# A change to a kernel

A Trainium2 kernel in raw Bass. Each change is traced through the code before it is run; then its result is given, and at the end why.

## The inputs

From the reference program:

~~~python
kernel_name = 'mk_decoder_postln_d1_seqx_r8_41d2c4'
~~~

The reference program's inputs, by name, type and shape:

~~~text
x: float32 [32, 64, 512]
ctx_4096: float32 [32, 64, 512]
L0_attn_Wq: float32 [512, 4096]
L0_attn_Wk: float32 [512, 1024]
L0_attn_Wv: float32 [512, 1024]
L0_attn_Wo: float32 [4096, 512]
L0_attn_bo: float32 [512]
L0_xattn_Wq: float32 [64, 64]
L0_xattn_bq: float32 [64]
L0_xattn_Wk: float32 [64, 64]
L0_xattn_bk: float32 [64]
L0_xattn_Wv: float32 [64, 64]
L0_xattn_bv: float32 [64]
L0_xattn_Wo: float32 [64, 64]
L0_xattn_bo: float32 [64]
L0_ffn_weight: float32 [512, 512]
L0_ffn_bias: float32 [512]
L0_ffn_gate_w: float32 [8, 512]
L0_ffn_in_channel_scale: float32 [8, 512]
L0_ffn_out_channel_scale: float32 [8, 512]
~~~

## The kernel

This version passes the check below. Parts that the changes do not touch are left out, as marked.

~~~python
from contextlib import ExitStack
import concourse.bass as bass
import numpy as np
from concourse import mybir
ALU = mybir.AluOpType
ACT = mybir.ActivationFunctionType
AX_X = mybir.AxisListType.X
F32 = mybir.dt.float32
F32R = mybir.dt.float32r
P = 128
BANK = 512
B, T, C = 32, 64, 512
TOKENS = B * T
G, REP, D = 8, 4, 128
KT = C // P
CHUNK = 512
CHUNKS = TOKENS // CHUNK
PAIRS = CHUNK // P
TILES = TOKENS // P
GCOLS = (REP + 2) * D
XH, LH = 8, 64
E = 8
PART = 32
PARTS = 3 * PART
EPS = 1e-5
ATTN_SCALE = float(D) ** -0.5
CROSS_SCALE = float(LH) ** -0.5
MASKED = -1e38
PROJ_TILES = REP + 2
ROPE_TILES = REP + 1
COS, SIN, MASK, IDENT, CONSTS = 0, T, 2 * T, 3 * T, 3 * T + P
BANK_PROJ, BANK_SCORE, BANK_TURN, BANK_ACC = 0, 2, 4, 6
(BANK_K, BANK_DIAG, _, BANK_IN, BANK_V, BANK_OUT, BANK_X2, BANK_MIX,
 BANK_SIGN, BANK_LOGIT, BANK_Q, BANK_CROSS, BANK_XS, _, BANK_ROUTE) = (k % 8 for k in range(15))
def decoder_layer(nc, x, ctx, wqkv, wo, attn_bo, consts, x_wq, x_bq, x_wk, x_bk, x_wv, x_bv,
                  x_wo, x_bo, f_w, f_bias, f_gate, f_in, f_out, out):
    outer = ExitStack()
    with outer:
        def sem(name):
            return outer.enter_context(nc.semaphore(name))
        def sb(stack, name, shape, dt=F32):
            return stack.enter_context(nc.sbuf_tensor(name, shape, dt))
        ps = outer.enter_context(nc.psum_tensor("ps", [P, 8, BANK], F32))
        resid = sb(outer, "resid", [P, TILES, C])
        const = sb(outer, "const", [P, CONSTS])
        cos, sin = const[:, COS:COS + T], const[:, SIN:SIN + T]
        causal, ident = const[:, MASK:MASK + T], const[:, IDENT:IDENT + P]
        blocks = sb(outer, "blocks", [P, 4, P])
        bo_row = blocks[:, :, :].rearrange("p a b -> p (a b)")
        bias_rows = sb(outer, "bias_rows", [P, 2, P])
        bias_cols = sb(outer, "bias_cols", [P, 2])
        one = ExitStack()
        x_high = sb(one, "x_high", [P, KT, TOKENS], F32R)
        x_low = sb(one, "x_low", [P, KT, TOKENS], F32R)
        w_high = sb(one, "w_high", [P, KT, GCOLS], F32R)
        w_low = sb(one, "w_low", [P, KT, GCOLS], F32R)
        wo_high = sb(one, "wo_high", [P, REP, C], F32R)
        wo_low = sb(one, "wo_low", [P, REP, C], F32R)
        stage = sb(one, "stage", [P, KT, GCOLS])
        q_rot = sb(one, "q_rot", [P, 2, 8, 2, T])
        k_rot = sb(one, "k_rot", [P, CHUNK])
        by_cos = sb(one, "by_cos", [P, 2, CHUNK])
        swapped = sb(one, "swapped", [P, 2, CHUNK])
        prob = sb(one, "prob", [P, 16, T])
        pt_high = sb(one, "pt_high", [P, PAIRS, 2, 2 * P], F32R)
        pt_low = sb(one, "pt_low", [P, PAIRS, 2, 2 * P], F32R)
        v_turn = sb(one, "v_turn", [P, CHUNK])
        v_high = sb(one, "v_high", [P, PAIRS, D], F32R)
        v_low = sb(one, "v_low", [P, PAIRS, D], F32R)
        o_high = sb(one, "o_high", [P, 2, REP, P], F32R)
        o_low = sb(one, "o_low", [P, 2, REP, P], F32R)
        row_max = sb(one, "row_max", [P, 16])
        row_sum = sb(one, "row_sum", [P, 16])
        row_inv = sb(one, "row_inv", [P, 16])
        stage_wo = stage[:, :, :].rearrange("p a b -> p (a b)")[:, 0:REP * C].rearrange("p (a b) -> p a b", a=REP)
        one.close()
        two = outer
        ctx_t = sb(two, "ctx_t", [P, 2, C])
        x1 = sb(two, "x1", [P, C])
        x2 = sb(two, "x2", [P, 2, C])
        x2_biased = sb(two, "x2_biased", [P, 2, C])
        x2_turn = sb(two, "x2_turn", [P, 2, KT, P])
        xq_turn = sb(two, "xq_turn", [P, KT, P])
        xk_turn = sb(two, "xk_turn", [P, KT, P])
        xv = sb(two, "xv", [P, 2, C])
        xprob = sb(two, "xprob", [P, XH, LH])
        xdiag = sb(two, "xdiag", [P, XH, P])
        xdiag_turn = sb(two, "xdiag_turn", [P, XH, P])
        xmix = sb(two, "xmix", [P, C])
        xsum2 = sb(two, "xsum2", [P, C])
        u = sb(two, "u", [P, KT, P])
        u_high = sb(two, "u_high", [P, KT, P], F32R)
# ... lines 93 to 100 left out
        gate_w = sb(two, "gate_w", [P, KT, E])
        scales_raw = sb(two, "scales_raw", [PARTS, 2, C])
        scales = sb(two, "scales", [PARTS, 2, C], F32R)
        stats = sb(two, "stats", [P, 3, 6])
        moments = sb(two, "moments", [P, 3, 2])
        var_eps = sb(two, "var_eps", [P, 3])
        rstd = sb(two, "rstd", [P, 3])
        offset = sb(two, "offset", [P, 3])
        minus_mean = sb(two, "minus_mean", [P, 3])
        norm_const = sb(two, "norm_const", [P, 3])
        x_max = sb(two, "x_max", [P, XH])
        x_sum = sb(two, "x_sum", [P, XH])
        x_inv = sb(two, "x_inv", [P, XH])
        r_max = sb(two, "r_max", [P, 1])
        r_exp = sb(two, "r_exp", [P, E])
        r_sum = sb(two, "r_sum", [P, 1])
        r_inv = sb(two, "r_inv", [P, 1])
        routing = sb(two, "routing", [P, PARTS], F32R)
        routing_turn = sb(two, "routing_turn", [PARTS, P], F32R)
        x_loaded = [sem(f"x_loaded{c}") for c in range(CHUNKS)]
        const_loaded, bo_loaded = sem("const_loaded"), sem("bo_loaded")
        wqkv_loaded, wo_loaded = sem("wqkv_loaded"), sem("wo_loaded")
        x_turned, x_high_done, x_low_done = sem("x_turned"), sem("x_high_done"), sem("x_low_done")
        zeroed, biased = sem("zeroed"), sem("biased")
        w_high_done, w_low_done = sem("w_high_done"), sem("w_low_done")
        wo_high_done, wo_low_done = sem("wo_high_done"), sem("wo_low_done")
        projected = sem("projected")
        swap_done, cos_done, sin_done, rotated = sem("swap_done"), sem("cos_done"), sem("sin_done"), sem("rotated")
        scored, masked, max_done, shifted = sem("scored"), sem("masked"), sem("max_done"), sem("shifted")
        exp_done, sum_done, inv_done, normed = sem("exp_done"), sem("sum_done"), sem("inv_done"), sem("normed")
        pt_turned, pt_high_done, pt_low_done = sem("pt_turned"), sem("pt_high_done"), sem("pt_low_done")
        v_copied, v_turned, v_high_done, v_low_done = (
            sem("v_copied"), sem("v_turned"), sem("v_high_done"), sem("v_low_done"))
        mixed, o_high_done, o_low_done = sem("mixed"), sem("o_high_done"), sem("o_low_done")
        out_projected, resid_added = sem("out_projected"), sem("resid_added")
        small_loaded, blocks_loaded, bias_loaded = sem("small_loaded"), sem("blocks_loaded"), sem("bias_loaded")
        ctx_loaded = [sem("ctx_loaded0"), sem("ctx_loaded1")]
        blocks_zeroed, diag_zeroed = sem("blocks_zeroed"), sem("diag_zeroed")
        sign_step = sem("sign_step")
        scales_zeroed, scales_high, scales_ready = sem("scales_zeroed"), sem("scales_high"), sem("scales_ready")
        routed_high = sem("routed_high")
        norm_step = [sem(f"norm_step{k}") for k in (1, 2, 3)]
        var_done = [sem(f"var_done{k}") for k in (1, 2, 3)]
        offset_done = [sem(f"offset_done{k}") for k in (1, 2, 3)]
        rstd_done = [sem(f"rstd_done{k}") for k in (1, 2, 3)]
        x1_done, x1_copied, x2_done, x3_done = sem("x1_done"), sem("x1_copied"), sem("x2_done"), sem("x3_done")
        k_projected, v_projected, q_projected = sem("k_projected"), sem("v_projected"), sem("q_projected")
# ... lines 148 to 164 left out
        ALL = G * CHUNKS
        SMALL, BLOCKS, BIASES = 16 * 9, 16 * 8, 16 * 8
        def over_groups(eng, iteration, finish):
            for c in range(CHUNKS):
                iteration(c, 0, c, c == 0, False)
            with eng.Fori(1, G - 1) as g:
                for c in range(CHUNKS):
                    iteration(g * CHUNKS + c, g, c, False, False)
            for c in range(CHUNKS):
                iteration(ALL - CHUNKS + c, G - 1, c, False, True)
            finish(ALL)
        PEEL, TAIL = 8, 2
        def fixed_step(step, i):
            step(i, i % 2, *(0 <= i - k < TILES for k in range(-1, 6)))
        def over_tiles(eng, step):
            for i in range(2, PEEL):
                fixed_step(step, i)
            with eng.Fori(0, (TILES - TAIL - PEEL) // 2) as h:
                for odd in range(2):
                    step(h * 2 + (PEEL + odd), odd, True, True, True, True, True, True, True)
            for i in range(TILES - TAIL, TILES + 5):
                fixed_step(step, i)
        def resid_tile(i):
            return resid[:, i, :] if isinstance(i, int) else \
                resid[:, :, :].rearrange("p i c -> p (i c)")[:, bass.ts(i, C)]
        def score_columns(b, j):
            return (b // 2) * 4 + 2 * j + b % 2
        @block.sync
        def _(sp):
            sp.dma_start(const[:, :], consts).then_inc(const_loaded, 16)
            xt = x.rearrange("(i p) c -> p i c", p=P)
            for c in range(CHUNKS):
                sp.dma_start(resid[:, c * PAIRS:(c + 1) * PAIRS, :],
                             xt[:, c * PAIRS:(c + 1) * PAIRS, :]).then_inc(x_loaded[c], 16)
                if c == 0:
                    sp.dma_start(stage[:, :, :], wqkv[0]).then_inc(wqkv_loaded, 16)
                    sp.dma_start(bo_row, attn_bo.partition_broadcast(P)).then_inc(bo_loaded, 16)
            def load_wo(g):
                sp.wait_ge(w_low_done, g + PROJ_TILES)
                sp.dma_start(stage_wo, wo[g]).then_inc(wo_loaded, 16)
            def load_wqkv(g):
                sp.wait_ge(wo_low_done, g)
                sp.dma_start(stage[:, :, :], wqkv[g]).then_inc(wqkv_loaded, 16)
# ... lines 208 to 227 left out
            def step(i, odd, n, a, b, c, d, e, f):
                if a:
                    if not isinstance(i, int) or i >= 2:
                        sp.wait_ge(v_projected, i - 1)
                    sp.dma_start(ctx_t[:, odd, :], ct[i] if isinstance(i, int) else
                                 ctx[bass.ts(i, P), :]).then_inc(ctx_loaded[odd], 16)
                if not isinstance(i, int) or i >= 6:
                    store(i - 6, odd)
            def store(t, slot):
                sp.wait_ge(x3_done, t + 1)
                sp.dma_start(ot[t] if isinstance(t, int) else out[bass.ts(t, P), :],
                             final[:, slot, :]).then_inc(stored[slot], 16)
# ... lines 240 to 254 left out
        def _(pe):
            mm = nc.tensor.matmul
            pe.wait_ge(const_loaded, 16)
            def turn_x(c):
                pe.wait_ge(x_loaded[c], 16)
                for t in range(c * PAIRS, (c + 1) * PAIRS):
                    if t >= 6:
                        pe.wait_ge(x_low_done, t - 5)
                    for k in range(KT):
                        last = nc.tensor.transpose(ps[:, 2 + t % 6, k * P:(k + 1) * P],
                                                   resid[:, t, k * P:(k + 1) * P], ident)
                    last.then_inc(x_turned, 1)
            def project(j, c):
                acc = ps[:, BANK_PROJ + j % 2, :]
                cols = slice(j * D, (j + 1) * D)
                tok = slice(c * CHUNK, (c + 1) * CHUNK)
                for k in range(KT):
                    mm(acc, w_high[:, k, cols], x_high[:, k, tok], start=(k == 0), stop=False)
                    mm(acc, w_high[:, k, cols], x_low[:, k, tok], start=False, stop=False)
                    last = mm(acc, w_low[:, k, cols], x_high[:, k, tok], start=False, stop=(k == KT - 1))
                last.then_inc(projected, 1)
            def turn_probs(m):
                for h in range(2):
                    pe.wait_ge(normed, 2 * m + h + 1)
                    for q in range(2):
                        for j in range(2):
                            seg = (2 * h + q) * 4 + 2 * j
                            last = nc.tensor.transpose(
                                ps[:, BANK_TURN + h, (2 * q + j) * P:(2 * q + j + 1) * P],
                                prob[:, seg:seg + 2, :].rearrange("p a b -> p (a b)"), ident)
                    last.then_inc(pt_turned, 1)
            def mix(m, r):
                bank = (BANK_ACC, BANK_ACC + 1, BANK_TURN, BANK_TURN + 1)[r]
                pe.wait_ge(pt_low_done, 2 * m + r // 2 + 1)
                pe.wait_ge(v_low_done, m + 1)
                if r == 2:
                    pe.wait_ge(pt_low_done, 2 * m + 1)
                rhs_high = pt_high[:, r, :, :].rearrange("p a b -> p (a b)")
                rhs_low = pt_low[:, r, :, :].rearrange("p a b -> p (a b)")
                mm(ps[:, bank, :], v_high[:, r, :], rhs_high, start=True, stop=False)
                mm(ps[:, bank, :], v_high[:, r, :], rhs_low, start=False, stop=False)
                mm(ps[:, bank, :], v_low[:, r, :], rhs_high, start=False, stop=True).then_inc(mixed, 1)
            def out_project(m, r):
                pe.wait_ge(o_low_done, 4 * m + r + 1)
                if r >= 2:
                    pe.wait_ge(resid_added, 4 * m + r - 1)
                acc = ps[:, BANK_ACC + r % 2, :]
                for h in range(REP):
                    mm(acc, o_high[:, r % 2, h, :], wo_high[:, h, :], start=(h == 0), stop=False)
                    mm(acc, o_high[:, r % 2, h, :], wo_low[:, h, :], start=False, stop=False)
                    last = mm(acc, o_low[:, r % 2, h, :], wo_high[:, h, :], start=False, stop=(h == REP - 1))
                last.then_inc(out_projected, 1)
            def score(n, first):
                pe.wait_ge(rotated, ROPE_TILES * (n + 1))
                if not first:
                    pe.wait_ge(masked, 2 * n)
                for h in range(2):
                    for b in range(4 * h, 4 * h + 4):
                        for j in range(2):
                            col = (score_columns(b, j) % 8) * T
                            last = mm(ps[:, BANK_SCORE + h, col:col + T],
                                      q_rot[:, j, b, :, :].rearrange("p a t -> p (a t)"),
                                      k_rot[:, b * T:(b + 1) * T], start=True, stop=True)
                    last.then_inc(scored, 1)
            def attention_a(m):
                if not isinstance(m, int) or m >= 1:
                    pe.wait_ge(o_low_done, 4 * m)
                turn_probs(m)
            def attention_b(m):
                if not isinstance(m, int) or m >= 1:
                    pe.wait_ge(resid_added, 4 * m)
                for r in range(PAIRS):
                    mix(m, r)
            def iteration(n, g, c, first, last_group):
# ... lines 329 to 331 left out
                for j in range(ROPE_TILES):
                    if j == 0 and not first:
                        pe.wait_ge(v_low_done, n)
                    if j == 1 and not first:
                        pe.wait_ge(v_copied, n)
# ... lines 337 to 340 left out
                    if first and j == 0:
                        pe.wait_ge(x_low_done, PAIRS)
                    if first:
                        pe.wait_ge(w_low_done, j + 1)
# ... lines 345 to 354 left out
                pe.wait_ge(v_copied, n + 1)
                for r in range(PAIRS):
                    last = nc.tensor.transpose(ps[:, BANK_PROJ, r * P:(r + 1) * P],
                                               v_turn[:, r * P:(r + 1) * P], ident)
                last.then_inc(v_turned, 1)
# ... lines 360 to 363 left out
                if not first:
                    if c == 0:
                        pe.wait_ge(wo_low_done, g)
                    if c == 1:
                        pe.wait_ge(wo_low_done, g + 1)
                    for r in range(PAIRS):
                        if r == 3 and last_group and c == CHUNKS - 1:
                            pe.wait_ge(blocks_loaded, BLOCKS)
# ... lines 372 to 375 left out
            def step(i, odd, n, a, b, c, d, e, f):
# ... lines 377 to 379 left out
                if a:
# ... lines 381 to 385 left out
                    else:
                        pe.wait_ge(v_low_done, ALL)
                        pe.wait_ge(o_low_done, 4 * (ALL - 1))
                    for k in range(KT):
                        last = mm(ps[:, BANK_K, k * P:(k + 1) * P], ctx_t[:, odd, k * P:(k + 1) * P],
                                  blocks[:, 1, :], start=True, stop=True)
                    last.then_inc(k_projected, 1)
                if not old and i == 4:
# ... lines 394 to 410 left out
                if e:
                    pe.wait_ge(routing_copied, t4 + 1)
                    pe.wait_ge(sum2_done, min(i - 2, TILES) if not old else i - 2)
                    for k in range(KT):
                        last = mm(ps[:, BANK_IN, k * P:(k + 1) * P], scales[:, 0, k * P:(k + 1) * P],
                                  routing_turn[:, :], start=True, stop=True)
                    last.then_inc(in_scaled, 1)
                if a:
                    if old or i >= 1:
                        pe.wait_ge(x_shifted, i)
                    mm(ps[:, BANK_V, :], blocks[:, 2, :], ctx_t[:, odd, :], start=True, stop=True)\
                        .then_inc(v_projected, 1)
                if e:
                    pe.wait_ge(x_shifted, i if old else min(i, TILES))
                    if old or t4 >= 1:
                        pe.wait_ge(out_scale_copied, t4)
                    mm(ps[:, BANK_OUT, :], routing_turn[:, :], scales[:, 1, :], start=True, stop=True)\
                        .then_inc(out_scale_ready, 1)
                if not old and i == 2:
                    pe.wait_ge(resid_added, 4 * ALL)
                if c:
# ... lines 432 to 435 left out
                    for h in range(XH):
                        l0 = (h % 4) * P + (h // 4) * LH
                        last = mm(ps[:, BANK_MIX, l0:l0 + LH], xdiag_turn[:, h, :], xv[:, odd, l0:l0 + LH],
                                  start=True, stop=True)
                    last.then_inc(x_mixed, 1)
                if d:
# ... lines 442 to 448 left out
                if a:
# ... lines 450 to 454 left out
                    for k in range(KT):
                        last = mm(ps[:, BANK_Q, k * P:(k + 1) * P], x1[:, k * P:(k + 1) * P],
                                  blocks[:, 0, :], start=True, stop=True)
                    last.then_inc(q_projected, 1)
                if e:
# ... lines 460 to 464 left out
                    for k in range(KT):
                        mm(ps[:, BANK_SIGN, :], u_high[:, k, :], sign_w[:, k, :], start=(k == 0), stop=False)
                        last = mm(ps[:, BANK_SIGN, :], u_low[:, k, :], sign_w[:, k, :], start=False,
                                  stop=(k == KT - 1))
                    last.then_inc(signed_done, 1)
                if d:
# ... lines 471 to 473 left out
                    for k in range(KT):
                        last = mm(ps[:, BANK_LOGIT, 0:E], x2_turn[:, o1, k, :], gate_w[:, k, :],
                                  start=(k == 0), stop=(k == KT - 1))
                    last.then_inc(logits_done, 1)
                if c:
# ... lines 479 to 481 left out
                    elif t2:
                        pe.wait_ge(sum2_done, t2)
                    mm(ps[:, BANK_CROSS, :], blocks[:, 3, :], xmix[:, :], start=True, stop=True)\
                        .then_inc(cross_done, 1)
                if a:
# ... lines 487 to 494 left out
                    for hh in range(2):
                        rows = slice(hh * LH, (hh + 1) * LH)
                        for lt in range(KT):
                            for bb in range(2):
                                cols = slice(bb * T, (bb + 1) * T)
                                last = mm(ps[bb * T:(bb + 1) * T, BANK_XS + hh, lt * LH:(lt + 1) * LH],
                                          xq_turn[rows, lt, cols], xk_turn[rows, lt, cols],
                                          start=True, stop=True)
                    last.then_inc(x_scored, 1)
            def finish(n):
                m = n - 1
                pe.wait_ge(x_shifted, 1)
                attention_a(m)
                attention_b(m)
                for r in range(3):
                    out_project(m, r)
                pe.wait_ge(o_low_done, 4 * ALL)
                fixed_step(step, 1)
                out_project(m, 3)
# ... lines 514 to 517 left out
        def _(act):
            def copy(dst, src):
                return nc.scalar.activation(dst, src, ACT.Copy)
            def split_x_high(c):
                for t in range(c * PAIRS, (c + 1) * PAIRS):
                    act.wait_ge(x_turned, t + 1)
                    copy(x_high[:, :, t * P:(t + 1) * P],
                         ps[:, 2 + t % 6, :].rearrange("p (k t) -> p k t", k=KT)).then_inc(x_high_done, 1)
            def swap(n, c, j):
                slot, bank = (c + j) % 2, BANK_PROJ + j % 2
                act.wait_ge(projected, PROJ_TILES * n + j + 1)
                if not isinstance(n, int) or ROPE_TILES * n + j >= 2:
                    act.wait_ge(rotated, ROPE_TILES * n + j - 1)
                copy(swapped[0:64, slot, :], ps[64:128, bank, :])
                copy(swapped[64:128, slot, :], ps[0:64, bank, :]).then_inc(swap_done, 1)
            def exponential(m):
                for h in range(2):
                    act.wait_ge(shifted, 2 * m + h + 1)
                    half = prob[:, 8 * h:8 * h + 8, :]
                    nc.scalar.activation(half, half, ACT.Exp, scale=ATTN_SCALE).then_inc(exp_done, 1)
            def turn_high(m):
                for h in range(2):
                    act.wait_ge(pt_turned, 2 * m + h + 1)
                    if not isinstance(m, int) or m >= 1:
                        act.wait_ge(mixed, 4 * m)
                    for b in range(2):
                        rows = slice(b * T, (b + 1) * T)
                        last = copy(pt_high[rows, 2 * h:2 * h + 2, b, :],
                                    ps[rows, BANK_TURN + h, :].rearrange("p (q j) -> p q j", q=2))
                    last.then_inc(pt_high_done, 1)
            def mixed_high(m, r):
                bank = (BANK_ACC, BANK_ACC + 1, BANK_TURN, BANK_TURN + 1)[r]
                act.wait_ge(mixed, 4 * m + r + 1)
                if r >= 2 or not isinstance(m, int) or m >= 1:
                    act.wait_ge(out_projected, 4 * m + r - 1)
                src = ps[:, bank, :].rearrange("p (b h t) -> p b h t", b=2, h=REP)
                dst = o_high[:, r % 2, :, :].rearrange("p h (b t) -> p b h t", b=2)
                copy(dst, src).then_inc(o_high_done, 1)
            def apply_norm(k, dst, src, done):
                nc.scalar.activation(dst, src, ACT.Identity, bias=offset[:, k:k + 1], scale=rstd[:, k:k + 1])\
                    .then_inc(done, 1)
            def step(i, odd, n, a, b, c, d, e, f):
                old = not isinstance(i, int)
                t0, t1, t2, t3, t4, t5 = i + 1, i - 1, i - 2, i - 3, i - 4, i - 5
                o1 = 1 - odd
                if e:
                    act.wait_ge(routing_turned, t4 + 1)
                    if old or t4 >= 1:
                        act.wait_ge(out_scale_ready, t4)
                    copy(routing_turn[:, :], ps[0:PARTS, BANK_ROUTE, 0:P]).then_inc(routing_copied, 1)
                if c:
                    for h in range(2):
                        act.wait_ge(diag_turned, 2 * t2 + h + 1)
                        if h == 0 and (old or t2 >= 1):
                            act.wait_ge(x_mixed, t2)
                        copy(xdiag_turn[:, 4 * h:4 * h + 4, :],
                             ps[:, BANK_DIAG + h, :].rearrange("p (h q) -> p h q", h=4)).then_inc(diag_copied, 1)
                if b:
# ... lines 576 to 583 left out
                if a:
                    copy(x1[:, :], resid_tile(i)).then_inc(x1_copied, 1)
                if e:
                    act.wait_ge(u_done, t4 + 1)
                    if old or t4 >= 1:
                        act.wait_ge(signed_done, t4)
                    copy(u_high[:, :, :], u[:, :, :]).then_inc(u_high_done, 1)
                    act.wait_ge(out_scale_ready, t4 + 1)
                    if old or t4 >= 1:
                        act.wait_ge(scaled_done, t4)
                    copy(out_scale[:, :], ps[:, BANK_OUT, :]).then_inc(out_scale_copied, 1)
                if c:
                    act.wait_ge(x_mixed, t2 + 1)
                    if old or t2 >= 1:
                        act.wait_ge(cross_done, t2)
                    copy(xmix[:, :], ps[:, BANK_MIX, :]).then_inc(mix_copied, 1)
                if d:
                    act.wait_ge(x2_turned, t3 + 1)
                    if old or t3 >= 2:
                        act.wait_ge(u_done, t3 - 1)
                    copy(x2_turn[:, o1, :, :], ps[:, BANK_X2, :].rearrange("p (k t) -> p k t", k=KT))\
                        .then_inc(x2_copied, 1)
                if a:
                    act.wait_ge(v_projected, i + 1)
                    if old or i >= 2:
                        act.wait_ge(x_mixed, i - 1)
                    nc.scalar.activation(xv[:, odd, :], ps[:, BANK_V, :], ACT.Identity, bias=bias_cols[:, 0:1])\
                        .then_inc(xv_copied, 1)
                if d:
                    act.wait_ge(r_max_done, t3 + 1)
                    if old or t3 >= 1:
                        act.wait_ge(routed, t3)
                    nc.scalar.activation(r_exp[:, :], ps[:, BANK_LOGIT, 0:E], ACT.Exp, bias=r_max[:, 0:1],
                                         accum_out=r_sum[:, 0:1]).then_inc(r_exp_done, 1)
                if n:
                    act.wait_ge(offset_done[0], t0 + 1)
                if f:
                    if old or t5 >= 2:
                        act.wait_ge(stored[o1], (i - 6 + odd) * 8 if old else 16 * (t5 // 2))
                    act.wait_ge(offset_done[2], t5 + 1)
                    apply_norm(2, final[:, o1, :], xsum3[:, o1, :], x3_done)
                if n:
                    apply_norm(0, resid_tile(t0), resid_tile(t0), x1_done)
            def iteration(n, g, c, first, last_group):
                m = n - 1
                if first:
                    split_x_high(0)
                    act.wait_ge(zeroed, 1)
                swap(n, c, 0)
                if not first:
                    exponential(m)
                for j in range(1, ROPE_TILES):
                    if first and j < CHUNKS:
                        split_x_high(j)
                    swap(n, c, j)
                    if j == REP - 1 and not first:
                        turn_high(m)
                act.wait_ge(projected, PROJ_TILES * (n + 1))
                if not first:
                    act.wait_ge(v_turned, n)
                copy(v_turn[:, :], ps[:, BANK_PROJ + 1, :]).then_inc(v_copied, 1)
                if not first:
                    mixed_high(m, 0)
                    mixed_high(m, 1)
                act.wait_ge(v_turned, n + 1)
                if not first:
                    act.wait_ge(mixed, 4 * n)
                copy(v_high[:, :, :], ps[:, BANK_PROJ, :].rearrange("p (r d) -> p r d", r=PAIRS))\
                    .then_inc(v_high_done, 1)
                last_chunk = last_group and c == CHUNKS - 1
                if last_chunk:
                    fixed_step(step, -1)
                if not first:
                    mixed_high(m, 2)
                if last_chunk:
                    exponential(n)
                if not first:
                    mixed_high(m, 3)
                if last_chunk:
                    act.wait_ge(bias_loaded, BIASES)
                    fixed_step(step, 0)
            def finish(n):
                m = n - 1
                turn_high(m)
                for r in range(PAIRS):
                    mixed_high(m, r)
                fixed_step(step, 1)
            over_groups(act, iteration, finish)
            over_tiles(act, step)
        @block.vector
        def _(dve):
            v = nc.vector
            v.memset(pt_high[:, :, :, :].bitcast(F32), 0.0)
            v.memset(pt_low[:, :, :, :].bitcast(F32), 0.0).then_inc(zeroed, 1)
            def low(dst, src, high):
                return v.tensor_tensor(dst, src, high, ALU.subtract)
            def split_w_high(g, n):
                dve.wait_ge(wqkv_loaded, 16 * g + 16)
                if n is not None:
                    dve.wait_ge(projected, PROJ_TILES * n)
                v.tensor_copy(w_high[:, :, :], stage[:, :, :]).then_inc(w_high_done, 1)
            def split_wo_high(g, n):
                dve.wait_ge(wo_loaded, 16 * g + 16)
                if n is not None:
                    dve.wait_ge(out_projected, 4 * n)
                v.tensor_copy(wo_high[:, :, :], stage_wo).then_inc(wo_high_done, 1)
            def split_x_low(c):
                for t in range(c * PAIRS, (c + 1) * PAIRS):
                    dve.wait_ge(x_high_done, t + 1)
                    hi = x_high[:, :, t * P:(t + 1) * P]
                    low(x_low[:, :, t * P:(t + 1) * P],
                        ps[:, 2 + t % 6, :].rearrange("p (k t) -> p k t", k=KT),
                        hi.bitcast(F32)).then_inc(x_low_done, 1)
            def add_bias(c):
                if c == 0:
                    dve.wait_ge(x_turned, TILES)
                    dve.wait_ge(bo_loaded, 16)
                for t in range(c * PAIRS, (c + 1) * PAIRS):
                    v.tensor_tensor(resid[:, t, :], resid[:, t, :], bo_row, ALU.add).then_inc(biased, 1)
            def split_first_w_high(j):
                cols = slice(j * D, (j + 1) * D)
                v.tensor_copy(w_high[:, :, cols], stage[:, :, cols]).then_inc(w_high_done, 1)
            dve.wait_ge(const_loaded, 16)
# ... lines 707 to 710 left out
            def times_cos(n, c, j):
                slot, bank = (c + j) % 2, BANK_PROJ + j % 2
                dve.wait_ge(swap_done, ROPE_TILES * n + j + 1)
                if not isinstance(n, int) or ROPE_TILES * n + j >= 2:
                    dve.wait_ge(rotated, ROPE_TILES * n + j - 1)
                v.tensor_tensor(by_cos[:, slot, :].rearrange("p (b t) -> p b t", t=T),
                                ps[:, bank, :].rearrange("p (b t) -> p b t", t=T),
                                cos.unsqueeze(1).to_broadcast([P, 8, T]), ALU.mult).then_inc(cos_done, 1)
            def shift(m):
# ... lines 720 to 726 left out
                for h in range(2):
                    seg = slice(8 * h, 8 * h + 8)
                    dve.wait_ge(masked, 2 * m + h + 1)
                    v.tensor_reduce(row_max[:, seg], prob[:, seg, :], AX_X, ALU.max).then_inc(max_done, 1)
                for h in range(2):
                    seg = slice(8 * h, 8 * h + 8)
                    dve.wait_ge(max_done, 2 * m + h + 1)
                    v.tensor_tensor(prob[:, seg, :], prob[:, seg, :],
                                    row_max[:, seg].unsqueeze(2).to_broadcast([P, 8, T]),
                                    ALU.subtract).then_inc(shifted, 1)
            def sums(m):
                for h in range(2):
                    seg = slice(8 * h, 8 * h + 8)
                    dve.wait_ge(exp_done, 2 * m + h + 1)
                    v.tensor_reduce(row_sum[:, seg], prob[:, seg, :], AX_X, ALU.add).then_inc(sum_done, 1)
                for h in range(2):
                    seg = slice(8 * h, 8 * h + 8)
                    dve.wait_ge(sum_done, 2 * m + h + 1)
                    v.reciprocal(row_inv[:, seg], row_sum[:, seg]).then_inc(inv_done, 1)
            def normalise_probs(m):
                for h in range(2):
                    seg = slice(8 * h, 8 * h + 8)
                    dve.wait_ge(inv_done, 2 * m + h + 1)
                    v.tensor_tensor(prob[:, seg, :], prob[:, seg, :],
                                    row_inv[:, seg].unsqueeze(2).to_broadcast([P, 8, T]),
                                    ALU.mult).then_inc(normed, 1)
            def turn_low(m):
                for h in range(2):
                    dve.wait_ge(pt_high_done, 2 * m + h + 1)
                    for b in range(2):
                        rows = slice(b * T, (b + 1) * T)
                        last = low(pt_low[rows, 2 * h:2 * h + 2, b, :],
                                   ps[rows, BANK_TURN + h, :].rearrange("p (q j) -> p q j", q=2),
                                   pt_high[rows, 2 * h:2 * h + 2, b, :].bitcast(F32))
                    last.then_inc(pt_low_done, 1)
            def mixed_low(m, r):
                bank = (BANK_ACC, BANK_ACC + 1, BANK_TURN, BANK_TURN + 1)[r]
                dve.wait_ge(o_high_done, 4 * m + r + 1)
                perm = "p h (b t) -> p b h t"
                low(o_low[:, r % 2, :, :].rearrange(perm, b=2),
                    ps[:, bank, :].rearrange("p (b h t) -> p b h t", b=2, h=REP),
                    o_high[:, r % 2, :, :].bitcast(F32).rearrange(perm, b=2)).then_inc(o_low_done, 1)
            def add(m, c, r):
                dve.wait_ge(out_projected, 4 * m + r + 1)
                tile = resid[:, c * PAIRS + r, :]
                v.tensor_tensor(tile, ps[:, BANK_ACC + r % 2, :], tile, ALU.add).then_inc(resid_added, 1)
            def stats_of(k, t, src):
                v.bn_stats(stats[:, k, :], src).then_inc(norm_step[k], 1)
            def stats_landed(k, t):
                dve.wait_ge(norm_step[k], 2 * t + 1)
                if not isinstance(t, int) or t >= 1:
                    dve.wait_ge(rstd_done[k], t)
                    if k != 1:
                        dve.wait_ge(offset_done[k], t)
            def moments_of(k):
                v.bn_aggr(moments[:, k, :], stats[:, k, :]).then_inc(norm_step[k], 1)
            def step(i, odd, n, a, b, c, d, e, f):
# ... lines 784 to 834 left out
                if d:
                    dve.wait_ge(logits_done, t3 + 1)
                    v.tensor_reduce(r_max[:, :], ps[:, BANK_LOGIT, 0:E], AX_X, ALU.max, negate=True)\
                        .then_inc(r_max_done, 1)
                if d:
# ... lines 840 to 859 left out
                if a:
# ... lines 861 to 867 left out
                    for hh in range(2):
                        seg = slice(4 * hh, 4 * hh + 4)
                        last = v.tensor_tensor(
                            xprob[:, seg, :],
# ... lines 872 to 876 left out
            def sign_tile(k):
                if k:
                    dve.wait_ge(sign_step, 3 * k)
                v.tensor_scalar(below[:, :], raw_w[:, k, :], 0.0, None, ALU.is_lt).then_inc(sign_step, 1)
                v.tensor_scalar(raw_w[:, k, :], raw_w[:, k, :], 0.0, None, ALU.is_gt).then_inc(sign_step, 1)
                dve.wait_ge(sign_step, 3 * k + 2)
                v.tensor_tensor(sign_w[:, k, :], raw_w[:, k, :], below[:, :], ALU.subtract).then_inc(sign_step, 1)
            def iteration(n, g, c, first, last_group):
                m, mc = n - 1, (c - 1) % CHUNKS
                first_group = isinstance(g, int) and g == 0
                last_chunk = last_group and c == CHUNKS - 1
                if not first:
                    shift(m)
                times_cos(n, c, 0)
                if first:
                    split_x_low(1)
                times_cos(n, c, 1)
                if not first:
                    sums(m)
                    normalise_probs(m)
                for j in range(2, ROPE_TILES):
                    if first and j < CHUNKS:
                        split_x_low(j)
                    times_cos(n, c, j)
                    if j == REP - 1 and not first:
                        turn_low(m)
                if not first:
                    mixed_low(m, 0)
                    mixed_low(m, 1)
                dve.wait_ge(v_high_done, n + 1)
                low(v_low[:, :, :], ps[:, BANK_PROJ, :].rearrange("p (r d) -> p r d", r=PAIRS),
                    v_high[:, :, :].bitcast(F32)).then_inc(v_low_done, 1)
                if c == CHUNKS - 1 and not last_group:
                    split_w_high(g + 1, n + 1)
                if last_chunk:
                    dve.wait_ge(projected, ALL * PROJ_TILES)
                    for k, value in enumerate((EPS, -0.5, -1.0)):
                        v.memset(norm_const[:, k:k + 1], value).then_inc(diag_zeroed, 1)
                    v.memset(xdiag[:, :, :], 0.0).then_inc(diag_zeroed, 1)
                    v.memset(scales_raw[:, :, :], 0.0).then_inc(scales_zeroed, 1)
                    v.memset(routing[:, :].bitcast(F32), 0.0).then_inc(scales_zeroed, 1)
                    fixed_step(step, -1)
                    shift(n)
                if not first:
                    if first_group:
                        dve.wait_ge(biased, n * PAIRS)
                    add(m, mc, 0)
                    mixed_low(m, 2)
                    add(m, mc, 1)
                    mixed_low(m, 3)
                    if last_chunk:
                        sums(n)
                        normalise_probs(n)
                        dve.wait_ge(bias_loaded, BIASES)
                        fixed_step(step, 0)
                    add(m, mc, 2)
                    add(m, mc, 3)
                if first_group:
                    add_bias(c)
                    if c == CHUNKS - 1:
                        dve.wait_ge(biased, TILES)
                        v.memset(blocks[:, :, :], 0.0).then_inc(blocks_zeroed, 1)
                if c == 0:
                    split_wo_high(g, None if first else n)
            def finish(n):
# ... lines 942 to 956 left out
                dve.wait_ge(scales_high, 1)
                rows = slice(PART, PART + E)
                low(scales[rows, :, :], scales_raw[rows, :, :], scales[rows, :, :].bitcast(F32))\
                    .then_inc(scales_ready, 1)
                dve.wait_ge(scales_zeroed, 2)
# ... lines 962 to 966 left out
        def _(pool):
            gp = nc.gpsimd
            def split_w_low(g):
                pool.wait_ge(w_high_done, g + PROJ_TILES)
                gp.tensor_tensor(w_low[:, :, :], stage[:, :, :], w_high[:, :, :].bitcast(F32),
                                 ALU.subtract).then_inc(w_low_done, 1)
            def split_wo_low(g):
                pool.wait_ge(wo_high_done, g + 1)
                gp.tensor_tensor(wo_low[:, :, :], stage_wo, wo_high[:, :, :].bitcast(F32),
                                 ALU.subtract).then_inc(wo_low_done, 1)
# ... lines 977 to 990 left out
            for j in range(PROJ_TILES):
                cols = slice(j * D, (j + 1) * D)
                pool.wait_ge(w_high_done, j + 1)
                gp.tensor_tensor(w_low[:, :, cols], stage[:, :, cols], w_high[:, :, cols].bitcast(F32),
                                 ALU.subtract).then_inc(w_low_done, 1)
            def iteration(n, g, c, first, last_group):
                rotate(n, c, 0, first)
                for j in range(1, ROPE_TILES):
                    rotate(n, c, j, first)
                if c == CHUNKS - 1 and not last_group:
                    split_w_low(g + 1)
                if c == 0:
                    split_wo_low(g)
            over_groups(pool, iteration, lambda n: None)
            pool.wait_ge(diag_zeroed, 4)
            def power(k, t, used):
                one = slice(k, k + 1)
                pool.wait_ge(norm_step[k], 2 * t + 2)
                if not isinstance(t, int) or t >= 1:
                    pool.wait_ge(used, t)
                gp.tensor_tensor(var_eps[:, one], moments[:, k, 1:2], norm_const[:, 0:1], ALU.add)\
                    .then_inc(var_done[k], 1)
                if k != 1:
                    gp.tensor_tensor(minus_mean[:, one], moments[:, k, 0:1], norm_const[:, 2:3], ALU.mult)\
                        .then_inc(var_done[k], 1)
                pool.wait_ge(var_done[k], (1 if k == 1 else 2) * (t + 1))
                gp.tensor_tensor(rstd[:, one], var_eps[:, one], norm_const[:, 1:2], ALU.pow)\
                    .then_inc(rstd_done[k], 1)
                if k != 1:
                    pool.wait_ge(rstd_done[k], t + 1)
                    gp.tensor_tensor(offset[:, one], minus_mean[:, one], rstd[:, one], ALU.mult)\
                        .then_inc(offset_done[k], 1)
            def step(i, odd, n, a, b, c, d, e, f):
# ... lines 1024 to 1035 left out
                if b:
# ... lines 1037 to 1039 left out
                    for bb in range(2):
                        rows = slice(bb * T, (bb + 1) * T)
                        gp.tensor_tensor(xdiag[rows, :, bb * T:(bb + 1) * T], xprob[rows, :, :],
                                         x_inv[rows, :].unsqueeze(2).to_broadcast([T, XH, LH]), ALU.mult)\
                            .then_inc(x_normed, 1)
                        pool.wait_ge(x_normed, 2 * t1 + bb + 1)
# ... lines 1046 to 1062 left out
def _shape_constants():
    freqs = (1.0 / np.float32(10000.0) ** (np.arange(0, D, 2, dtype=np.float32) / D)).astype(np.float32)
    angle = np.arange(T, dtype=np.float32)[None, :] * freqs[:, None]
    cos, sin = np.cos(angle).astype(np.float32), np.sin(angle).astype(np.float32)
    table = np.zeros((P, CONSTS), np.float32)
    table[:, COS:COS + T] = np.concatenate([cos, cos])
    table[:, SIN:SIN + T] = np.concatenate([-sin, sin])
    late = np.arange(T)[None, :] > (np.arange(P) % T)[:, None]
    table[:, MASK:MASK + T] = np.where(late, np.float32(MASKED), np.float32(0))
    table[:, IDENT:IDENT + P] = np.eye(P, dtype=np.float32)
    return table
def _halves(w, heads):
    return w.reshape(C, heads, D // 2, 2).transpose(0, 1, 3, 2).reshape(C, heads, D)
def kernel(**inputs):
# ... lines 1077 to 1093 left out
    arrays = {f"in_{k}": np.ascontiguousarray(v) for k, v in arrays.items()}
    nc = bacc.Bacc("TRN2", target_bir_lowering=False, num_devices=1)
    args = [nc.dram_tensor(k, v.shape, mybir.dt.from_np(v.dtype), kind="ExternalInput").ap()
            for k, v in arrays.items()]
    args.append(nc.dram_tensor("out", (TOKENS, C), F32, kind="ExternalOutput").ap())
# ... lines 1099 to 1102 left out
~~~

## The check

Each version is built for the chip and then run in the instruction-level simulator with its race detector on. The run must end, and the outputs must be finite and agree with the reference within bounds. A version can fail by a data race, a semaphore race, a deadlock, NaN or inf, wrong values, a read of memory that it has not written, or a refusal by the build. The simulator fills memory that was never written with NaN and refuses most reads of bytes that still belong to an earlier tile.

## Change 1, to the kernel above

~~~diff
--- before.py
+++ after.py
@@ -62,10 +62,9 @@
         by_cos = sb(one, "by_cos", [P, 2, CHUNK])
         swapped = sb(one, "swapped", [P, 2, CHUNK])
         prob = sb(one, "prob", [P, 16, T])
-        pt_high = sb(one, "pt_high", [P, PAIRS, 2, 2 * P], F32R)
-        pt_low = sb(one, "pt_low", [P, PAIRS, 2, 2 * P], F32R)
+        pt = sb(one, "pt", [P, PAIRS, 2, 2 * P], F32R)
         v_turn = sb(one, "v_turn", [P, CHUNK])
-        v_high = sb(one, "v_high", [P, PAIRS, D], F32R)
+        v_high = sb(one, "v_high", [P, PAIRS, 2, D], F32R)
         v_low = sb(one, "v_low", [P, PAIRS, D], F32R)
         o_high = sb(one, "o_high", [P, 2, REP, P], F32R)
         o_low = sb(one, "o_low", [P, 2, REP, P], F32R)
@@ -121,7 +120,7 @@
         const_loaded, bo_loaded = sem("const_loaded"), sem("bo_loaded")
         wqkv_loaded, wo_loaded = sem("wqkv_loaded"), sem("wo_loaded")
         x_turned, x_high_done, x_low_done = sem("x_turned"), sem("x_high_done"), sem("x_low_done")
-        zeroed, biased = sem("zeroed"), sem("biased")
+        biased = sem("biased")
         w_high_done, w_low_done = sem("w_high_done"), sem("w_low_done")
         wo_high_done, wo_low_done = sem("wo_high_done"), sem("wo_low_done")
         projected = sem("projected")
@@ -289,11 +288,11 @@
                 pe.wait_ge(v_low_done, m + 1)
                 if r == 2:
                     pe.wait_ge(pt_low_done, 2 * m + 1)
-                rhs_high = pt_high[:, r, :, :].rearrange("p a b -> p (a b)")
-                rhs_low = pt_low[:, r, :, :].rearrange("p a b -> p (a b)")
-                mm(ps[:, bank, :], v_high[:, r, :], rhs_high, start=True, stop=False)
-                mm(ps[:, bank, :], v_high[:, r, :], rhs_low, start=False, stop=False)
-                mm(ps[:, bank, :], v_low[:, r, :], rhs_high, start=False, stop=True).then_inc(mixed, 1)
+                for b in range(2):
+                    acc, rows = ps[:, bank, b * 2 * P:(b + 1) * 2 * P], slice(b * T, (b + 1) * T)
+                    mm(acc, v_high[:, r, b, :], pt[:, r, b, :], start=True, stop=False)
+                    last = mm(acc, v_low[rows, r, :], pt[rows, r, b, :], start=False, stop=True)
+                last.then_inc(mixed, 1)
             def out_project(m, r):
                 pe.wait_ge(o_low_done, 4 * m + r + 1)
                 if r >= 2:
@@ -542,7 +541,7 @@
                         act.wait_ge(mixed, 4 * m)
                     for b in range(2):
                         rows = slice(b * T, (b + 1) * T)
-                        last = copy(pt_high[rows, 2 * h:2 * h + 2, b, :],
+                        last = copy(pt[rows, 2 * h:2 * h + 2, b, :],
                                     ps[rows, BANK_TURN + h, :].rearrange("p (q j) -> p q j", q=2))
                     last.then_inc(pt_high_done, 1)
             def mixed_high(m, r):
@@ -628,7 +627,6 @@
                 m = n - 1
                 if first:
                     split_x_high(0)
-                    act.wait_ge(zeroed, 1)
                 swap(n, c, 0)
                 if not first:
                     exponential(m)
@@ -648,8 +646,12 @@
                 act.wait_ge(v_turned, n + 1)
                 if not first:
                     act.wait_ge(mixed, 4 * n)
-                copy(v_high[:, :, :], ps[:, BANK_PROJ, :].rearrange("p (r d) -> p r d", r=PAIRS))\
-                    .then_inc(v_high_done, 1)
+                for b in range(2):
+                    rows = slice(b * T, (b + 1) * T)
+                    for half in range(2):
+                        last = copy(v_high[half * T:(half + 1) * T, :, b, :],
+                                    ps[rows, BANK_PROJ, :].rearrange("p (r d) -> p r d", r=PAIRS))
+                last.then_inc(v_high_done, 1)
                 last_chunk = last_group and c == CHUNKS - 1
                 if last_chunk:
                     fixed_step(step, -1)
@@ -673,8 +675,6 @@
         @block.vector
         def _(dve):
             v = nc.vector
-            v.memset(pt_high[:, :, :, :].bitcast(F32), 0.0)
-            v.memset(pt_low[:, :, :, :].bitcast(F32), 0.0).then_inc(zeroed, 1)
             def low(dst, src, high):
                 return v.tensor_tensor(dst, src, high, ALU.subtract)
             def split_w_high(g, n):
@@ -754,10 +754,10 @@
                 for h in range(2):
                     dve.wait_ge(pt_high_done, 2 * m + h + 1)
                     for b in range(2):
-                        rows = slice(b * T, (b + 1) * T)
-                        last = low(pt_low[rows, 2 * h:2 * h + 2, b, :],
+                        rows, others = slice(b * T, (b + 1) * T), slice((1 - b) * T, (2 - b) * T)
+                        last = low(pt[others, 2 * h:2 * h + 2, b, :],
                                    ps[rows, BANK_TURN + h, :].rearrange("p (q j) -> p q j", q=2),
-                                   pt_high[rows, 2 * h:2 * h + 2, b, :].bitcast(F32))
+                                   pt[rows, 2 * h:2 * h + 2, b, :].bitcast(F32))
                     last.then_inc(pt_low_done, 1)
             def mixed_low(m, r):
                 bank = (BANK_ACC, BANK_ACC + 1, BANK_TURN, BANK_TURN + 1)[r]
@@ -904,8 +904,11 @@
                     mixed_low(m, 0)
                     mixed_low(m, 1)
                 dve.wait_ge(v_high_done, n + 1)
-                low(v_low[:, :, :], ps[:, BANK_PROJ, :].rearrange("p (r d) -> p r d", r=PAIRS),
-                    v_high[:, :, :].bitcast(F32)).then_inc(v_low_done, 1)
+                for b in range(2):
+                    rows = slice(b * T, (b + 1) * T)
+                    last = low(v_low[rows, :, :], ps[rows, BANK_PROJ, :].rearrange("p (r d) -> p r d", r=PAIRS),
+                               v_high[rows, :, b, :].bitcast(F32))
+                last.then_inc(v_low_done, 1)
                 if c == CHUNKS - 1 and not last_group:
                     split_w_high(g + 1, n + 1)
                 if last_chunk:
~~~

### Trace

1. The diff, hunk by hunk.
- Buffers: `pt_high` and `pt_low` (8192 B per partition each) become one `pt` [P,4,2,256]. `v_high` grows from [P,4,128] to [P,4,2,128].
- Semaphores: `zeroed` goes.
- PE `mix`: one bank was filled by three 512-column matmuls. It is now filled in two 256-column halves, each by a K=128 and a K=64 matmul; `mixed` still rises by one.
- ACT `turn_high`: it writes `pt` at (rows b, index b).
- ACT `iteration`: the wait on `zeroed` goes, and `v_high` is written by four 64-partition copies from BANK_PROJ.
- DVE: two memsets go. `turn_low` writes `pt[others, ..., b, :]`. `v_low` is written in two halves.

2. Does the new algebra give the same product? For b=0, `pt[0:64, r, 0, :]` is the high part of block 0's probabilities and `pt[64:128, r, 0, :]` is the low part. `v_high[:, r, 0, :]` holds tokens 0..63 of pair r on partitions 0..63 and again on 64..127, since `half` runs over both destinations while `rows` is fixed by b. The K=128 matmul therefore gives vh·ph + vh·pl. The K=64 one takes `v_low[0:64]` with `pt[0:64]` and adds vl·ph. For b=1, high sits on 64..127 and low on 0..63. `v_high[:, r, 1, :]` holds tokens 64..127 twice, and `v_low[64:128]` meets `pt[64:128]`. These are the same three terms as before, and the dropped blocks only ever contributed zeros.

3. Does the output layout hold? The old rhs flattened (b, 256), so block b filled columns 256b..256b+255. The new `acc` is `b * 2 * P:(b + 1) * 2 * P`, i.e. 0..255 and 256..511. `mixed_high` reads "p (b h t)" with b outermost, which matches.

4. PSUM flags. Each mix issues start b=0, accumulate b=0, start b=1, accumulate b=1, all in one bank. The Trainium skill's PSUM page says a start clears the written bits over the whole 2 KiB bank in the touched quadrants but leaves the data. When b=1 starts, b=0 has had its last matmul, and matmuls complete in program order, so the cleared bits of columns 0..255 are never needed again. The b=1 start sets bits for 256..511 and the next matmul adds there. The two groups are never open together.

5. Row tiles in one bank. The K=64 matmuls sit on rows 0..63 and 64..127 and both write the same bank on all quadrants. The TensorE tiling rule in the Trainium skill warns of different row tiles writing one bank at once. Is that possible here? Between them stands the b=1 K=128 matmul, which uses all rows, those of both tiles included. The two tiles therefore are not neighbours in the stream. After the b=1 low matmul, `mix(m, r+1)` moves to another bank and begins with a full-height matmul. The warned pair does not arise.

6. Who writes each byte of `pt` before its first read? `turn_high` for h=0,1 and b=0,1 writes `pt[rows, 2h:2h+2, b, :]`. `turn_low` writes the complementary rows for the same indices. Together they cover 128 partitions × 4 × 2 × 256, so no zero fill is needed. `mix` waits `pt_low_done >= 2m + r//2 + 1`: for m=0, values 1,1,2,2 for r=0..3, and r=2 reads indices written in half h=1. That closes the removed memsets and `zeroed`.

7. Reuse of `pt`. At m=1, ACT waits `mixed >= 4` before its first copy, and 4 is reached by the last matmul of mix(0,3). DVE has no wait of its own on `mixed`, and it now writes rows the PE read. It waits `pt_high_done >= 2m+h+1`, incremented after that ACT wait, so the order carries over. At m=15 it is `mixed >= 60`, the same shape. `last` in `mix` is the b=1 low matmul, and in-order completion covers the three before it.

8. Inside `turn_low`: b=0 reads `pt[0:64,..,0]` and writes `pt[64:128,..,0]`; b=1 reads `pt[64:128,..,1]` and writes `pt[0:64,..,1]`. All four regions are disjoint, so the adjacent DVE instructions have no hazard. Each has one PSUM and one SBUF input, both at the same start partition, within the one-PSUM-input rule. The output starts at 64 against 0 or the reverse. The Trainium skill's Vector page tests input and output quadrants separately to decide holding and sets no ban on their differing.

9. `v_high` and `v_low`. ACT waits `v_turned >= n+1` and `mixed >= 4n`, then makes four copies; the cross-half ones resemble `swap`'s 64↔0 copies. Sources are [64,4,128] and destinations `[64, :, b, :]` are [64,4,128]. `v_high_done` comes from the fourth copy on a strict FIFO queue. DVE waits for it, so no DVE read meets ACT in BANK_PROJ. It reads `v_high[rows, :, b, :]`, which was written with half=b. `v_low_done` comes with the second half. It rises once per iteration, so PE's `v_low_done >= m+1` in `mix` and the wait `v_low_done, n` before BANK_PROJ is refilled keep their values.

10. The WAR on `v_low`: DVE's writes follow `v_high_done >= n+1`, which follows `mixed >= 4n`. At n=0 there is no reader. At n=1 all four mixes of m=0 are done. Ordered.

11. Addresses move: after `pt`, v_turn and v_high start 8192 B lower, and everything from v_low on moves 6144 B lower. Could a phase-two buffer now land on a live one? Phase-one buffers before `pt` sum to 141312 B (32768·2 + 12288·2 + 8192·2 + 12288 + 8192 + 2048 + 4096·3). The printed phase-two buffers reach 45056 B at `u_high`, then an unprinted group, then about 8.5 KiB more. The unprinted group would need some 87 KB to reach `pt`; its declarations are left out, but names used elsewhere (`raw_w`, `sign_w`, `final`, `xsum3`) suggest far less. Offsets below `pt` are unchanged, and the total shrinks.

12. Operand legality: `pt`, `v_high` and `v_low` are all F32R and are written as F32R by ACT or DVE. Matmul N is 256, within one bank, and both K=64 operands start at the same partition, 0 or 64. M=128 uses all columns. The Trainium skill does not give a bar on F32R with 64 rows; PE already slices fp32 operands at rows 64..127 for `x_scored`.

13. Forecast: no fault is found. The riskiest access is DVE's crossed write into `pt[others, ...]` against the previous chunk's matmuls. It is closed by `act.wait_ge(mixed, 4 * m)` through `pt_high_done`. The second risk, the repeated start in one bank, is closed by the b=0 group ending first. The version should pass; what remains is the DVE partition crossing and the row-tiled F32R matmul.

Verdict before the run: it passes the check (chance of passing: 88 in 100).

### Result

The version failed with a data race.

~~~text
PsumBankConflict: PSUM bank conflict (core 0): PE WRITE(ps) and the earlier PE WRITE(ps) both use PSUM bank 6, partitions 0-31, and nothing orders them: the earlier instruction is PE instruction #238 and engine PE is only synchronized with PE instructions through #208. PSUM collision: two Tensor Engine matmuls from different row tiles (stationary operands at SBUF partitions 0 and 64, tiling mode 64x128) write the same PSUM bank quadrant (partitions 0-127 and 0-127) without ordering. The PE array runs different row tiles of one tiling mode concurrently; on trn2 this is NRT error 1004 (PSUM_COLLISION) at 4 or more fp32 columns per matmul and silently wrong sums at 1-2 columns.
Prior Instruction I-486 :  PE Matmult out=[dt.float32@ps_set+3072:[[4096, 128], [1, 256]]] in=[dt.float32r@pt_set:[[2048, 64], [1, 256]], dt.float32r@v_low_set:[[512, 64], [1, 128]]] start_tensor_calc=False stop_tensor_calc=True tile_size=(64, 128) tile_position=(0, 0) 
Current Instruction I-488 :  PE Matmult out=[dt.float32@ps_set+3328:[[4096, 128], [1, 256]]] in=[dt.float32r@pt_set+131328:[[2048, 64], [1, 256]], dt.float32r@v_low_set+32768:[[512, 64], [1, 128]]] start_tensor_calc=False stop_tensor_calc=True tile_size=(64, 128) tile_position=(64, 0)  update:S[mixed]++1
~~~

## Trying a fix

Step 5 raised this hazard and cleared it wrongly. The message pairs I-486, the b=0 product of `v_low[rows, r, :]` from partition 0, with I-488, the b=1 product from partition 64. Both write bank 6 on all quadrants in tiling mode 64x128, at offsets 3072 and 3328, which are the two halves of `acc`. The K=128 matmul issued between them is no wait: PE is #238 at the first product and synchronized only through #208. The changed line `last = mm(acc, v_low[rows, r, :], ...)` brought in the two row tiles. One repair is to make the second wait for the completion of the first. A new semaphore does so and leaves `mixed` and its 4-per-chunk counts alone. The loop serves all four banks. The `x_scored` row tiles use separate banks, `BANK_XS + hh`.

~~~diff
--- before.py
+++ after.py
@@ -121,5 +121,5 @@
         wqkv_loaded, wo_loaded = sem("wqkv_loaded"), sem("wo_loaded")
         x_turned, x_high_done, x_low_done = sem("x_turned"), sem("x_high_done"), sem("x_low_done")
-        biased = sem("biased")
+        half_mixed, biased = sem("half_mixed"), sem("biased")
         w_high_done, w_low_done = sem("w_high_done"), sem("w_low_done")
         wo_high_done, wo_low_done = sem("wo_high_done"), sem("wo_low_done")
@@ -292,5 +292,9 @@
                     acc, rows = ps[:, bank, b * 2 * P:(b + 1) * 2 * P], slice(b * T, (b + 1) * T)
                     mm(acc, v_high[:, r, b, :], pt[:, r, b, :], start=True, stop=False)
+                    if b == 1:
+                        pe.wait_ge(half_mixed, 4 * m + r + 1)
                     last = mm(acc, v_low[rows, r, :], pt[rows, r, b, :], start=False, stop=True)
+                    if b == 0:
+                        last.then_inc(half_mixed, 1)
                 last.then_inc(mixed, 1)
             def out_project(m, r):
~~~

The b=0 low product raises `half_mixed` to 4m+r+1, and the b=1 low product starts only at that count, so the two row tiles are ordered. The increment precedes its wait on PE, so no deadlock follows, and the next increment comes after the wait. One semaphore replaces the removed `zeroed`. Reuse of a bank by the next chunk is ordered through `mixed`. What remains is a fault hidden behind this one, such as the crossed DVE write. Chance of passing: 90 in 100.

The patched version passed the check.

The run confirms the order: with the `half_mixed` wait the detector finds no collision, and the build and the values pass. The patched version was not run on a chip. The patch cures the fault. It gives up any overlap of the two `v_low` row tiles, while the b=1 `v_high` matmul stays ahead of the wait. A wait before that matmul would serve too, with more order than needed.

## Why change 1 failed

The deciding rule is in the message and in the Trainium skill's PSUM page: software has to order two TensorE writes from different row tiles of one tiling mode into one bank and quadrant. Writing disjoint columns does not lift it. Before the change every matmul of `mix` was full height, so queue order was enough. On trn2 the collision is an error or wrong sums; whether the intervening full-array matmul would separate these two was not run.

The trace in hindsight. Step 5 found the hazard and closed it wrongly: "The warned pair does not arise". It took a K=128 matmul between the two tiles as separating them. The TensorE tiling guide quoted on the PSUM page asks software "to ensure synchronization between them", and the diff puts no wait between b=0 and b=1. Step 4's program-order argument concerns the written bits and does not supply that synchronization. Step 13 inherits the error: it finds no fault, ranks DVE's crossed write and the repeated start as the top risks, and concludes that the version should pass. The patched version keeps both of those and passes.

The printed code held a clue. Step 12 cited the `x_scored` matmuls only for their row slices, not for the separate banks that their two row halves write.

Step 11 has a small slip. The printed phase-two buffers after the unprinted group come to 9512 B, about 9.3 KiB rather than 8.5. Its margin of some 87 KB still stands. No second fault showed in the run.

To carry over. When a change slices matmul operands to fewer than 128 rows at different start partitions, check that the resulting row tiles of one tiling mode write different PSUM banks or different 32-partition quadrants of a bank, or are ordered by a wait or an explicit drain. Do not count disjoint columns, or a full-height matmul issued between them, as that order.
